# A change to a kernel

A Trainium2 kernel in raw Bass. Each change is traced through the code before it is run; then its result is given, and at the end why.

## The inputs

From the reference program:

~~~python
kernel_name = 'mk_adj_resnorm_d1_adj_r2_208f80'
_drawn_inputs = setup_inputs
def setup_inputs(seed: int=0):
    np.random.seed(seed)
    _w = jnp.asarray
    def _rec_inputs():
        import jax
        import jax.numpy as jnp
        _gk = jax.random.key(seed)
        x = 0.0001732 + 1 * jax.random.normal(jax.random.fold_in(_gk, 1), (5120, 64), jnp.float32)
        _a = jax.random.bernoulli(jax.random.fold_in(_gk, 2), 0.00078125, (5120, 5120))
        _af = _a.astype(jnp.float32)
        _af = _af * jax.random.uniform(jax.random.fold_in(_gk, 3), (5120, 5120), jnp.float32, 0.05, 0.02)
        adj = _af
        return (x, adj)
    x, adj = _rec_inputs()
    def _L0_gnn_setup():
        import jax, jax.numpy as jnp
        import numpy as np
        N_USERS = 2048
        N_ITEMS = 3072
        EMB = 64
        LN_EPS = 1e-05
        key = jax.random.key(seed)
        ks = jax.random.split(key, 10)
        N = N_USERS + N_ITEMS
        ego = jax.random.normal(ks[0], (N, EMB), jnp.float32)
        adj = (jax.random.uniform(ks[1], (N, N), jnp.float32) < 0.01).astype(jnp.float32) * 0.02
        xav = float(np.sqrt(6.0 / (EMB + EMB)))
        W_u = jax.random.uniform(ks[2], (EMB, EMB), jnp.float32, -xav, xav)
        W_i = jax.random.uniform(ks[3], (EMB, EMB), jnp.float32, -xav, xav)
        diag_u = jax.random.uniform(ks[4], (N_USERS,), jnp.float32, 0.99, 1.01)
        diag_i = jax.random.uniform(ks[5], (N_ITEMS,), jnp.float32, 0.99, 1.01)
        par_u = jax.random.uniform(ks[6], (2,), jnp.float32, 0.0, 0.99)
        par_i = jax.random.uniform(ks[7], (2,), jnp.float32, 0.0, 0.99)
        ln_gamma = jnp.ones((EMB,), jnp.float32)
        ln_beta = jnp.zeros((EMB,), jnp.float32)
        return {'ego_embeddings': ego, 'adj': adj, 'W_u': W_u, 'diag_u': diag_u, 'par_u': par_u, 'W_i': W_i, 'diag_i': diag_i, 'par_i': par_i, 'ln_gamma': ln_gamma, 'ln_beta': ln_beta}
    _L0_gnn_all = _L0_gnn_setup()
    _L0_gnn_in = {k: v for k, v in _L0_gnn_all.items() if k in ('W_u', 'diag_u', 'par_u', 'W_i', 'diag_i', 'par_i', 'ln_gamma', 'ln_beta')}
    del _L0_gnn_all
    return {'x': x, 'adj': adj, 'L0_gnn_W_u': _L0_gnn_in['W_u'], 'L0_gnn_diag_u': _L0_gnn_in['diag_u'], 'L0_gnn_par_u': _L0_gnn_in['par_u'], 'L0_gnn_W_i': _L0_gnn_in['W_i'], 'L0_gnn_diag_i': _L0_gnn_in['diag_i'], 'L0_gnn_par_i': _L0_gnn_in['par_i'], 'L0_gnn_ln_gamma': _L0_gnn_in['ln_gamma'], 'L0_gnn_ln_beta': _L0_gnn_in['ln_beta']}
def setup_inputs(seed=0):
    import zlib
    import numpy as np
    out = dict(_drawn_inputs(seed))
    spreads = {'L0_gnn_ln_gamma': (1.0, 0.2), 'L0_gnn_ln_beta': (0.0, 0.1)}
    factors = {'L0_gnn_diag_u': 8.0, 'L0_gnn_W_i': 6.328, 'L0_gnn_diag_i': 8.0}
    for name, (base, spread) in spreads.items():
        noise = np.random.default_rng([zlib.crc32(name.encode()), seed]).standard_normal(out[name].shape)
        drawn = base * np.exp(spread * noise) if base else spread * noise
        out[name] = jnp.asarray(drawn.astype(out[name].dtype))
    for name, factor in factors.items():
        out[name] = (out[name] * factor).astype(out[name].dtype)
    return out
~~~

## The kernel

This version passes the check below.

~~~python
from contextlib import ExitStack
import concourse.bass as bass
from concourse import mybir
F32 = mybir.dt.float32
BF16 = mybir.dt.bfloat16
ALU = mybir.AluOpType
ACT = mybir.ActivationFunctionType
AX_X = mybir.AxisListType.X
P = 128
S = 32
R = P // S
V = 4
QUAD = P * V
BLOCK = 512
M = BLOCK // P
EPS = 1e-5
MOVES = {
    "vector": [(0, 0), (1, 1), (2, 2), (3, 3), (0, 1), (2, 3)],
    "scalar": [(1, 0), (3, 2), (0, 2), (1, 3), (2, 0), (3, 1)],
    "dma": [(0, 3), (1, 2), (2, 1), (3, 0)],
}
def build(nc, x, adj, W_u, diag_u, par_u, W_i, diag_i, par_i, gamma, beta, out):
    N, D = x.shape
    NU = diag_u.shape[0]
    QUADS = N // QUAD
    PAIRS = QUADS // 2
    LAST = PAIRS - 1
    VQ = 2 * LAST
    BLOCKS = N // BLOCK
    UQ = NU // QUAD
    UP = UQ // 2
    G = 2 * V
    assert N % (2 * QUAD) == 0 and N % BLOCK == 0 and NU % (2 * QUAD) == 0 and 2 * D == P
    x_rows = x.rearrange("(q p v) f -> p q v f", p=P, v=V)
    out_rows = out.rearrange("(q p v) f -> p q v f", p=P, v=V)
    adj_rows = adj.rearrange("(q p v) c -> q p v c", p=P, v=V)
    with ExitStack() as ctx:
        def sb(name, shape, dt=F32):
            return ctx.enter_context(nc.sbuf_tensor(name, shape, dt))
        def sem(name):
            return ctx.enter_context(nc.semaphore(name))
        raw = sb("raw", [P, QUADS, V, BLOCK])
        adjT = sb("adjT", [P, QUADS, R, QUAD])
        squares = sb("squares", [P, 2, R, QUAD])
        x_sb = sb("x_sb", [P, QUADS, V, D])
        e_sb = sb("e_sb", [P, QUADS, V, D])
        tT_sb = sb("tT_sb", [P, BLOCK])
        t_sb = sb("t_sb", [P, M, D])
        ident = sb("ident", [P, P])
        centre = sb("centre", [P, 2, D])
        w2 = sb("w2", [P, 2, P])
        zeros = sb("zeros", [P, 512], BF16)
        scale = sb("scale", [P, QUADS, V])
        par = sb("par", [P, 2, 2])
        par01 = sb("par01", [P, 2])
        gb = sb("gb", [P, 2, D])
        eps = sb("eps", [P, 1])
        stat = sb("stat", [P, PAIRS, 7, G])
        xT = adjT[:, 2 * LAST:QUADS, :, :].rearrange("p q i n -> p (q i) n")[:, 0:PAIRS, :]
        yT = e_sb[:, :, :, :].rearrange("p (b q) v f -> p b (q v f)", q=2)
        hT = raw[:, 0:2, :, :].rearrange("p q v c -> p (q v) c")[:, 0:PAIRS, :]
        h_ps = ctx.enter_context(nc.psum_tensor("h_ps", [P, PAIRS, 512], F32))
        t_ps = ctx.enter_context(nc.psum_tensor("t_ps", [P, BLOCK], F32))
        tr_ps = ctx.enter_context(nc.psum_tensor("tr_ps", [P, 2, 512], F32))
        raw_loaded = [sem(f"raw_loaded{q}") for q in range(QUADS)]
        x_loaded = sem("x_loaded")
        w_loaded = sem("w_loaded")
        scale_loaded = sem("scale_loaded")
        gb_loaded = sem("gb_loaded")
        w2_zeroed = sem("w2_zeroed")
        ident_zeroed = sem("ident_zeroed")
        ident_ready = sem("ident_ready")
        centre_set = sem("centre_set")
        centre_ready = sem("centre_ready")
        constants_ready = sem("constants_ready")
        xT_done = sem("xT_done")
        xT_copied = sem("xT_copied")
        yT_done = sem("yT_done")
        yT_copied = sem("yT_copied")
        y_done = sem("y_done")
        y_scaled = sem("y_scaled")
        par_ready = sem("par_ready")
        scale_ready = sem("scale_ready")
        e_ready = sem("e_ready")
        x2_ready = sem("x2_ready")
        quad_gathered = sem("quad_gathered")
        pair_spread = sem("pair_spread")
        quad_squared = sem("quad_squared")
        vector_moved = sem("vector_moved")
        scalar_moved = sem("scalar_moved")
        dma_moved = [sem(f"dma_moved{k}") for k in range(2)]
        tile_turned = sem("tile_turned")
        tile_stored = sem("tile_stored")
        gather_done = sem("gather_done")
        gather_copied = sem("gather_copied")
        t_turned = sem("t_turned")
        t_ready = sem("t_ready")
        hT_copied = sem("hT_copied")
        h_centred = sem("h_centred")
        squared1 = sem("squared1")
        summed1 = sem("summed1")
        rooted1 = sem("rooted1")
        inverted1 = sem("inverted1")
        scaled1 = sem("scaled1")
        times_gamma = sem("times_gamma")
        affine_done = sem("affine_done")
        summed2 = sem("summed2")
        centred2 = sem("centred2")
        squared2 = sem("squared2")
        varied2 = sem("varied2")
        rooted2 = sem("rooted2")
        inverted2 = sem("inverted2")
        out_ready = sem("out_ready")
        out_stored = sem("out_stored")
        block = ctx.enter_context(nc.Block())
        def wait(eng, s, n):
            if not isinstance(n, int) or n > 0:
                eng.wait_ge(s, n)
        def couple(b, c):
            return 2 * b + c // 2, 2 * (c % 2)
        def part(q, k, i, to):
            return squares[S * i:S * i + S, k, to, :], adjT[S * to:S * to + S, q, i, :]
        @block.sync
        def _(sp):
            def load(j, q):
                if q < VQ:
                    wait(sp, quad_squared, (j - 1) * VQ + q + 1)
                else:
                    wait(sp, tile_turned, (j - 1) * G + V * (q - VQ + 1))
                sp.dma_start(raw[:, q, :, :], adj_rows[q, :, :, bass.ds(j * BLOCK, BLOCK)])\
                    .then_inc(raw_loaded[q], 16)
            def move(j, q):
                for i, to in MOVES["dma"]:
                    src, dst = part(q, q % 2, i, to)
                    sp.dma_start(dst, src).then_inc(dma_moved[q % 2], 16)
            sp.dma_start(x_sb[:, :, :, :], x_rows).then_inc(x_loaded, 16)
            sp.wait_ge(w2_zeroed, 1)
            for k, w in enumerate((W_u, W_i)):
                for a in range(2):
                    sp.dma_start(w2[D * a:D * a + D, k, D * a:D * a + D], w).then_inc(w_loaded, 16)
            for q in range(QUADS):
                load(0, q)
            def whole_block(j):
                for q in range(QUADS):
                    load(j + 1, q)
                    if q < VQ:
                        move(j, q)
            whole_block(0)
            with sp.Fori(1, BLOCKS - 1) as j:
                whole_block(j)
            for q in range(VQ):
                sp.wait_ge(quad_squared, (BLOCKS - 1) * VQ + q + 1)
                move(BLOCKS - 1, q)
            for b in range(PAIRS):
                sp.wait_ge(out_ready, b + 1)
                sp.dma_start(out_rows[:, 2 * b:2 * b + 2, :, :], e_sb[:, 2 * b:2 * b + 2, :, :])\
                    .then_inc(out_stored, 16)
            sp.wait_ge(out_stored, 16 * PAIRS)
        @block.gpsimd
        def _(pool):
            nc.gpsimd.memset(ident[:, :], 0.0).then_inc(ident_zeroed, 1)
            nc.gpsimd.memset(w2[:, :, :], 0.0).then_inc(w2_zeroed, 1)
            pool.wait_ge(ident_zeroed, 1)
            nc.gpsimd.affine_select(out=ident[:, :], in_=ident[:, :], compare_op=ALU.not_equal, fill=1.0,
                                    base=0, pattern=[[-1, P]], channel_multiplier=1).then_inc(ident_ready, 1)
            for b in range(PAIRS):
                pool.wait_ge(y_scaled, b + 1)
                s = e_sb[:, 2 * b:2 * b + 2, :, :]
                nc.gpsimd.tensor_tensor(s, s, x_sb[:, 2 * b:2 * b + 2, :, :], ALU.add).then_inc(e_ready, 1)
            for k, g in enumerate((gamma, beta)):
                pool.dma_start(gb[:, k, :], g.partition_broadcast(P)).then_inc(gb_loaded, 16)
            pool.wait_ge(e_ready, PAIRS)
            x2 = x_sb[:, :, :, :].rearrange("p q v f -> p (q v) f")
            nc.gpsimd.tensor_tensor(x2, x2, x2, ALU.add).then_inc(x2_ready, 1)
            pool.wait_ge(gb_loaded, 16 * 2)
            pool.wait_ge(x2_ready, 1)
            nc.gpsimd.tensor_tensor(x2, x2, gb[:, 1:2, :].to_broadcast([P, QUADS * V, D]), ALU.add)\
                .then_inc(x2_ready, 1)
            nc.gpsimd.memset(centre[:, :, :], 0.0).then_inc(centre_set, 1)
            pool.wait_ge(centre_set, 1)
            for a in range(2):
                nc.gpsimd.memset(centre[D * a:D * a + D, a, :], -1.0 / D).then_inc(centre_set, 1)
            pool.wait_ge(centre_set, 3)
            cc = centre[:, :, :].rearrange("p a f -> p (a f)")
            nc.gpsimd.tensor_tensor(cc, cc, ident[:, :], ALU.add).then_inc(centre_ready, 1)
            for b in range(PAIRS):
                pool.wait_ge(scaled1, b + 1)
                if b == 0:
                    pool.wait_ge(x2_ready, 2)
                z = e_sb[:, 2 * b:2 * b + 2, :, :].rearrange("p q v f -> p (q v) f")
                nc.gpsimd.tensor_tensor(z, z, gb[:, 0:1, :].to_broadcast([P, G, D]), ALU.mult).then_inc(times_gamma, 1)
                pool.wait_ge(times_gamma, b + 1)
                nc.gpsimd.tensor_tensor(z, z, x2[:, G * b:G * b + G, :], ALU.add).then_inc(affine_done, 1)
        @block.scalar
        def _(act):
            for k, p in enumerate((par_u, par_i)):
                act.dma_start(par[:, k, :], p.partition_broadcast(P)).then_inc(scale_loaded, 16)
            for a, b, d in ((0, UQ, diag_u), (UQ, QUADS, diag_i)):
                act.dma_start(scale[:, a:b, :], d.rearrange("(q p v) -> p q v", p=P, v=V)).then_inc(scale_loaded, 16)
            for b in range(PAIRS):
                act.wait_ge(xT_done, b + 1)
                nc.scalar.copy(xT[:, b, :], h_ps[:, b, :]).then_inc(xT_copied, 1)
            for b in range(PAIRS):
                act.wait_ge(yT_done, b + 1)
                nc.scalar.copy(yT[:, b, :], h_ps[:, b, :]).then_inc(yT_copied, 1)
            def move(j, q):
                act.wait_ge(quad_squared, j * VQ + q + 1)
                for i, to in MOVES["scalar"]:
                    src, dst = part(q, q % 2, i, to)
                    last = nc.scalar.copy(dst, src)
                last.then_inc(scalar_moved, 1)
            def store(j, u):
                act.wait_ge(tile_turned, j * G + u + 1)
                nc.scalar.copy(adjT[:, VQ + u // V, :, P * (u % V):P * (u % V) + P],
                               tr_ps[:, u % 2, :].rearrange("p (m r) -> p m r", r=P)).then_inc(tile_stored, 1)
            for q in range(VQ):
                move(0, q)
            with act.Fori(1, BLOCKS) as j:
                for u in range(G):
                    store(j - 1, u)
                for q in range(VQ):
                    move(j, q)
            for u in range(G):
                store(BLOCKS - 1, u)
            act.wait_ge(constants_ready, 2)
            def rows(b):
                return e_sb[:, 2 * b:2 * b + 2, :, :].rearrange("p q v f -> p (q v f)")
            def root(b, of, to):
                return nc.scalar.activation(stat[:, b, to, :], stat[:, b, of, :], ACT.Sqrt,
                                            bias=eps[:, :], scale=1.0 / D)
            for n in range(PAIRS + 2):
                if n < PAIRS:
                    act.wait_ge(pair_spread, PAIRS * (BLOCKS - 1) + n + 1)
                    nc.scalar.copy(hT[:, n, :], h_ps[:, n, :]).then_inc(hT_copied, 1)
                    act.wait_ge(h_centred, n + 1)
                    nc.scalar.activation(rows(n), h_ps[:, n, :], ACT.Square).then_inc(squared1, 1)
                    act.wait_ge(summed1, n + 1)
                    root(n, 0, 1).then_inc(rooted1, 1)
                if 0 <= n - 1 < PAIRS:
                    act.wait_ge(centred2, n)
                    nc.scalar.activation(h_ps[:, n - 1, :], rows(n - 1), ACT.Square).then_inc(squared2, 1)
                if 0 <= n - 2:
                    act.wait_ge(varied2, n - 1)
                    root(n - 2, 4, 5).then_inc(rooted2, 1)
        @block.vector
        def _(dve):
            nc.vector.memset(zeros[:, :], 0.0).then_inc(constants_ready, 1)
            nc.vector.memset(eps[:, :], EPS).then_inc(constants_ready, 1)
            dve.wait_ge(scale_loaded, 16 * 4)
            nc.vector.tensor_tensor(par01[:, :], par[:, :, 0], par[:, :, 1], ALU.mult).then_inc(par_ready, 1)
            dve.wait_ge(par_ready, 1)
            for k, (a, b) in enumerate(((0, UQ), (UQ, QUADS))):
                nc.vector.tensor_scalar(scale[:, a:b, :], scale[:, a:b, :], par01[:, k:k + 1], None,
                                        ALU.mult).then_inc(scale_ready, 1)
            dve.wait_ge(scale_ready, 2)
            for b in range(PAIRS):
                dve.wait_ge(y_done, b + 1)
                s = scale[:, 2 * b:2 * b + 2, :].rearrange("p q v -> p (q v)").unsqueeze(2).to_broadcast([P, G, D])
                nc.vector.tensor_tensor(e_sb[:, 2 * b:2 * b + 2, :, :].rearrange("p q v f -> p (q v) f"),
                                        h_ps[:, b, :].rearrange("p (g f) -> p g f", f=D), s,
                                        ALU.mult).then_inc(y_scaled, 1)
            def square(j, q):
                k = q % 2
                dve.wait_ge(raw_loaded[q], 16 * (j + 1))
                if isinstance(j, int) and j == 0:
                    dve.wait_ge(quad_gathered, q + 1)
                elif k == 0:
                    dve.wait_ge(pair_spread, (j - 1) * PAIRS + q // 2 + 1)
                n = j * VQ + q - 1
                wait(dve, vector_moved, n)
                wait(dve, scalar_moved, n)
                wait(dve, dma_moved[k], 16 * len(MOVES["dma"]) * (j * (VQ // 2) + q // 2))
                nc.vector.transpose(squares[:, k, :, :].rearrange("p t (a r) -> p a t r", r=S),
                                    raw[:, q, :, :].rearrange("p v (m t c) -> p (v m) t c", t=R, c=S))\
                    .then_inc(quad_squared, 1)
            def move(j, q):
                dve.wait_ge(quad_squared, j * VQ + q + 1)
                for i, to in MOVES["vector"]:
                    src, dst = part(q, q % 2, i, to)
                    last = nc.vector.tensor_copy(dst, src)
                last.then_inc(vector_moved, 1)
            def finish_t(j):
                dve.wait_ge(gather_done, j + 1)
                nc.vector.tensor_copy(tT_sb[:, :], t_ps[:, :]).then_inc(gather_copied, 1)
                for half in range(2):
                    dve.wait_ge(t_turned, 2 * j + half + 1)
                    nc.vector.tensor_reduce(
                        t_sb[:, 2 * half:2 * half + 2, :],
                        tr_ps[:, half, 0:2 * P].rearrange("p (m s f) -> p m f s", m=2, s=2),
                        AX_X, ALU.add).then_inc(t_ready, 1)
            def whole_block(j):
                for q in range(VQ):
                    square(j, q)
                    move(j, q)
                finish_t(j)
            whole_block(0)
            with dve.Fori(1, BLOCKS) as j:
                whole_block(j)
            def over_row(b, k):
                return stat[:, b, k, :].unsqueeze(2).to_broadcast([P, G, D])
            def bank(b):
                return h_ps[:, b, :].rearrange("p (g f) -> p g f", f=D)
            def rows(b):
                return e_sb[:, 2 * b:2 * b + 2, :, :].rearrange("p q v f -> p (q v) f")
            def first_norm(b):
                dve.wait_ge(squared1, b + 1)
                nc.vector.tensor_reduce(stat[:, b, 0, :], rows(b), AX_X, ALU.add).then_inc(summed1, 1)
                dve.wait_ge(rooted1, b + 1)
                nc.vector.reciprocal(stat[:, b, 2, :], stat[:, b, 1, :]).then_inc(inverted1, 1)
                dve.wait_ge(inverted1, b + 1)
                nc.vector.tensor_tensor(rows(b), bank(b), over_row(b, 2), ALU.mult).then_inc(scaled1, 1)
            def second_mean(b):
                dve.wait_ge(affine_done, b + 1)
                nc.vector.tensor_reduce(stat[:, b, 3, :], rows(b), AX_X, ALU.add).then_inc(summed2, 1)
                dve.wait_ge(summed2, b + 1)
                nc.vector.scalar_tensor_tensor(rows(b), over_row(b, 3), -1.0 / D, rows(b), ALU.mult, ALU.add)\
                    .then_inc(centred2, 1)
            def second_norm(b):
                dve.wait_ge(squared2, b + 1)
                nc.vector.tensor_reduce(stat[:, b, 4, :], bank(b), AX_X, ALU.add).then_inc(varied2, 1)
                dve.wait_ge(rooted2, b + 1)
                nc.vector.reciprocal(stat[:, b, 6, :], stat[:, b, 5, :]).then_inc(inverted2, 1)
                dve.wait_ge(inverted2, b + 1)
                nc.vector.tensor_tensor(rows(b), rows(b), over_row(b, 6), ALU.mult).then_inc(out_ready, 1)
            for n in range(PAIRS + 2):
                if n < PAIRS:
                    first_norm(n)
                if 0 <= n - 1 < PAIRS:
                    second_mean(n - 1)
                if 0 <= n - 2:
                    second_norm(n - 2)
        @block.tensor
        def _(pe):
            pe.wait_ge(ident_ready, 1)
            pe.wait_ge(x_loaded, 16)
            for b in range(PAIRS):
                for c in range(4):
                    q, v = couple(b, c)
                    last = nc.tensor.transpose(h_ps[:, b, P * c:P * c + P],
                                               x_sb[:, q, v:v + 2, :].rearrange("p v f -> p (v f)"), ident[:, :])
                last.then_inc(xT_done, 1)
            pe.wait_ge(w_loaded, 16 * 4)
            for b in range(PAIRS):
                pe.wait_ge(xT_copied, b + 1)
                nc.tensor.matmul(h_ps[:, b, :], w2[:, 0 if b < UP else 1, :], xT[:, b, :],
                                 start=True, stop=True).then_inc(yT_done, 1)
            for b in range(PAIRS):
                pe.wait_ge(yT_copied, b + 1)
                for c in range(4):
                    last = nc.tensor.transpose(h_ps[:, b, P * c:P * c + P], yT[:, b, P * c:P * c + P], ident[:, :])
                last.then_inc(y_done, 1)
            def gather(j, b, c):
                q, v = couple(b, c)
                if c % 2 == 0:
                    pe.wait_ge(raw_loaded[q], 16 * (j + 1))
                for k in range(2):
                    last = nc.tensor.matmul(t_ps[D * k:D * k + D, :], e_sb[:, q, v + k, :], raw[:, q, v + k, :],
                                            start=(b == 0 and c == 0), stop=(b == LAST and c == 3))
                if b == LAST and c == 3:
                    last.then_inc(gather_done, 1)
                elif c % 2 == 1 and b < LAST and isinstance(j, int):
                    last.then_inc(quad_gathered, 1)
            def turn_tile(j, u):
                if u >= 2:
                    pe.wait_ge(tile_stored, j * G + u - 1)
                for m in range(M):
                    last = nc.tensor.transpose(tr_ps[:, u % 2, P * m:P * m + P],
                                               raw[:, VQ + u // V, u % V, P * m:P * m + P], ident[:, :])
                last.then_inc(tile_turned, 1)
            def turn_t(j, half):
                if half == 0:
                    pe.wait_ge(gather_copied, j + 1)
                pe.wait_ge(tile_stored, j * G + half + 1)
                for m in range(2):
                    last = nc.tensor.transpose(tr_ps[:, half, P * m:P * m + P],
                                               tT_sb[:, P * (2 * half + m):P * (2 * half + m + 1)], ident[:, :])
                last.then_inc(t_turned, 1)
            def spread(j, b, m):
                if m == 0 and b < LAST:
                    pe.wait_ge(vector_moved, j * VQ + 2 * b + 2)
                    pe.wait_ge(scalar_moved, j * VQ + 2 * b + 2)
                    for k in range(2):
                        pe.wait_ge(dma_moved[k], 16 * len(MOVES["dma"]) * (j * (VQ // 2) + b + 1))
                if m == 0 and b == LAST:
                    pe.wait_ge(tile_stored, (j + 1) * G)
                for k in range(2):
                    if b < LAST:
                        cols = adjT[:, 2 * b + k, :, :].rearrange("p i (v m r) -> p m v i r", v=V, m=M)[:, m, :, :, :]
                    else:
                        cols = adjT[:, 2 * b + k, m, :]
                    last = nc.tensor.matmul(h_ps[D * k:D * k + D, b, :], t_sb[:, m, :], cols,
                                            start=False, stop=(m == M - 1), skip_group_check=True)
                if m == M - 1:
                    last.then_inc(pair_spread, 1)
            def turn_over(j, more):
                def gather_more(c):
                    if more:
                        gather(j + 1, 0, c)
                turn_tile(j, 0)
                turn_tile(j, 1)
                turn_t(j, 0)
                turn_t(j, 1)
                gather_more(0)
                for half in range(2):
                    pe.wait_ge(t_ready, 2 * j + half + 1)
                    turn_tile(j, 2 + half)
                gather_more(1)
                turn_tile(j, 4)
                spread(j, 0, 0)
                turn_tile(j, 5)
                gather_more(2)
                spread(j, 0, 1)
                turn_tile(j, 6)
                gather_more(3)
                spread(j, 0, 2)
                turn_tile(j, 7)
                spread(j, 0, 3)
            for b in range(PAIRS):
                pe.wait_ge(e_ready, b + 1)
                for c in range(4):
                    gather(0, b, c)
            pe.wait_ge(constants_ready, 2)
            for b in range(PAIRS):
                nc.tensor.matmul(h_ps[:, b, :], zeros[:, 0:P], zeros[:, :], start=True, stop=True)
            with pe.Fori(1, BLOCKS) as j:
                turn_over(j - 1, True)
                for b in range(1, PAIRS):
                    for c in range(4):
                        gather(j, b, c)
                        spread(j - 1, b, c)
            def centre_h(b):
                if b == 0:
                    pe.wait_ge(centre_ready, 1)
                pe.wait_ge(hT_copied, b + 1)
                rows = h_ps[:, b, :].rearrange("p (s v f) -> p v s f", s=2, v=V)
                for v in range(V):
                    last = nc.tensor.matmul(rows[:, v, :, :], hT[:, b, P * v:P * v + P], centre[:, :, :],
                                            start=True, stop=True)
                last.then_inc(h_centred, 1)
            turn_over(BLOCKS - 1, False)
            for b in range(1, PAIRS):
                for m in range(M):
                    spread(BLOCKS - 1, b, m)
                centre_h(b - 1)
            centre_h(LAST)
_NAMES = ["x", "adj", "L0_gnn_W_u", "L0_gnn_diag_u", "L0_gnn_par_u", "L0_gnn_W_i", "L0_gnn_diag_i",
          "L0_gnn_par_i", "L0_gnn_ln_gamma", "L0_gnn_ln_beta"]
def kernel(**inputs):
    import numpy as np
    import concourse.bacc as bacc
    from concourse.bass_utils import run_bass_kernel_spmd
    nc = bacc.Bacc("TRN2", target_bir_lowering=False, num_devices=1)
    arrays, args = {}, []
    for name in _NAMES:
        a = np.ascontiguousarray(inputs[name])
        arrays[f"in_{name}"] = a
        args.append(nc.dram_tensor(f"in_{name}", a.shape, mybir.dt.from_np(a.dtype), kind="ExternalInput").ap())
    out = nc.dram_tensor("out_0", inputs["x"].shape, F32, kind="ExternalOutput").ap()
    build(nc, *args, out)
    r = run_bass_kernel_spmd(nc, [arrays], core_ids=[0])
    return r.results[0]["out_0"]
~~~

## The check

Each version is built for the chip and then run in the instruction-level simulator with its race detector on. The run must end, and the outputs must be finite and agree with the reference within bounds. A version can fail by a data race, a semaphore race, a deadlock, NaN or inf, wrong values, a read of memory that it has not written, or a refusal by the build. The simulator fills memory that was never written with NaN and refuses most reads of bytes that still belong to an earlier tile. The race detector takes semaphore waits and drains, with what follows from them, as order. Queue order serves between TensorE's matmuls and transposes, except in the row-tile case below; on another engine it does not order a compute instruction's write after an earlier compute instruction's read, whatever the distance. It also counts as data races, when nothing orders them, two engines on one PSUM bank and 32-partition quadrant, reads included; two matmuls from different row tiles of one tiling mode into one bank and quadrant; and two Pool instructions in which different Q7 cores both read or both write the same 16 partitions, the cores being counted from each operand's start partition. A wait on an engine's compute instruction covers its earlier compute instructions. Most reads of SBUF or PSUM bytes last written under another tensor's name are refused, padding included.

## Change 1, to the kernel above

~~~diff
--- before.py
+++ after.py
@@ -14,6 +14,7 @@
 BLOCK = 512
 M = BLOCK // P
 EPS = 1e-5
+T_AFTER = 5
 MOVES = {
     "vector": [(0, 0), (1, 1), (2, 2), (3, 3), (0, 1), (2, 3)],
     "scalar": [(1, 0), (3, 2), (0, 2), (1, 3), (2, 0), (3, 1)],
@@ -292,7 +293,8 @@
                 for q in range(VQ):
                     square(j, q)
                     move(j, q)
-                finish_t(j)
+                    if q == T_AFTER:
+                        finish_t(j)
             whole_block(0)
             with dve.Fori(1, BLOCKS) as j:
                 whole_block(j)
~~~

### Trace

1. The diff, by hunk.
   - Hunk 1 adds the module constant `T_AFTER = 5`. No buffer is touched.
   - Hunk 2 moves `finish_t(j)` in VectorE's `whole_block` from after the q loop to inside it, after `square(j, 5)` and `move(j, 5)`. It touches `t_ps`, `tT_sb`, `tr_ps`, `t_sb` and the semaphores `gather_done`, `gather_copied`, `t_turned`, `t_ready`. Indirectly it touches whatever the later `square` and `move` feed: `quad_squared` and `vector_moved`.

2. Sizes. N = 5120 and QUAD = 512, so QUADS = 10, PAIRS = 5, LAST = 4, VQ = 8, BLOCKS = 10 and G = 8. The q loop runs 0 to 7, so `q == T_AFTER` holds exactly once per block. `finish_t` still runs ten times, and the `gather_copied` and `t_ready` totals are unchanged. VectorE's new order in a block is squares and moves 0 to 5, then `finish_t`, then squares and moves 6 and 7.

3. Can VectorE pass its first wait in `finish_t(0)`, `dve.wait_ge(gather_done, j + 1)` with value 1?
   - PE issues `gather(0, b, c)` for all b and c, each needing `raw_loaded[q]` at 16 and `e_ready`.
   - SP's `load(0, q)` computes thresholds -8+q+1 for q < 8, and -8+4 and -8+8 for q = 8 and 9. All are at most 0, so `wait` drops them and all ten loads go out.
   - `e_ready` comes from Pool after `y_scaled`, which VectorE produced before its blocks.
   - Nothing here needs `quad_squared` 7 or 8, so `gather_done` reaches 1. VectorE then copies `t_ps` to `tT_sb` and raises `gather_copied` to 1.

4. Next wait: `dve.wait_ge(t_turned, 2 * j + half + 1)`, value 1 for j = 0, half 0. The increment is on the last transpose of `turn_t(0, 0)`.
   - PE passes `constants_ready` 2, issues the zero matmuls and enters `turn_over(0, True)`.
   - `turn_tile(0, 0)` and `turn_tile(0, 1)` have u < 2 and take no `tile_stored` wait, so `tile_turned` reaches 2.
   - `turn_t(0, 0)` waits `gather_copied` 1, which is met, then `pe.wait_ge(tile_stored, j * G + half + 1)`, value 1.

5. Who raises `tile_stored` to 1? Only ScalarE's `store(0, 0)`. ScalarE's program has `for q in range(VQ): move(0, q)` first, and only then the Fori whose first trip issues `store(0, u)`. So `store(0, 0)` sits behind `move(0, 6)` and `move(0, 7)` in ScalarE's stream. The Trainium skill's PSUM page calls that queue strict FIFO, so the store cannot pass them.

6. Can `move(0, 6)` on ScalarE proceed? It begins with `act.wait_ge(quad_squared, j * VQ + q + 1)`, value 7. The only increment of `quad_squared` is VectorE's transpose in `square`, one each. When VectorE stands in `finish_t(0)` it has issued squares 0 to 5, so the count is 6. Square 6 lies after `finish_t(0)` in VectorE's own stream.

7. The chain therefore closes. VectorE waits `t_turned` 1. PE waits `tile_stored` 1 before that transpose. ScalarE waits `quad_squared` 7 before that store. VectorE would issue the seventh square only after `t_turned`. No other instruction increments any of these three semaphores, so timing cannot open the cycle. In the old order all eight squares came before `finish_t(0)`, so ScalarE could finish its moves and reach the store.

8. Do squares 0 to 5 themselves get through?
   - `square(0, q)` waits `quad_gathered` q+1. PE gives 8 of these in the first gathers (b < LAST, odd c).
   - `square(0, 5)` has n = 4 for the threshold 0*8+5-1, so `vector_moved` and `scalar_moved` are awaited at 4. Its `dma_moved[1]` wait is 16*4*2 = 128.
   - SP's `whole_block(0)` issues `load(1, q)` after `quad_squared` q+1 and then `move(0, q)`, so moves 1 and 3 are issued once squares 1 and 3 are done, which gives 128.
   VectorE reaches `finish_t(0)` without obstruction.

9. Is there an earlier race on the way? The early `tensor_copy` reads `t_ps` after `gather_done`, the final accumulating matmul. `tT_sb` has no earlier reader in block 0. `t_sb` is not written before the stall. The `tr_ps` reduce is never reached. ScalarE holds no read of the `t_ps` bank, and VectorE's `squares` work is already issued under unchanged waits. Nothing fails before the stall.

10. A middle trip, j = 4, would have the same shape: `t_turned` 9 needs `tile_stored` 33, behind ScalarE's wait for `quad_squared` 39 while VectorE stands at 38. The first block already stops. The forecast is a deadlock in block 0 on every schedule, with VectorE, PE and ScalarE waiting on each other, and SP stuck at `load(1, 6)` on `quad_squared` 7.

Verdict before the run: it deadlocks (chance of passing: 2 in 100).

### Result

The version deadlocked.

~~~text
DeadlockException: Deadlock detected!
simulate(): machine quiescent with 23 timeline(s) still parked — deadlock:
  core 0 I-105: parked on SemWait { wait: SyncWait { sync_type: semaphore, id: 132, ant_name: Some("quad_squared"), wait_mode: sem_ge_imm, wait_value: Some(7), wait_reg: None }, receive_overhead_ns: 0 }
  core 0 I-1125: parked on SemWait { wait: SyncWait { sync_type: semaphore, id: 138, ant_name: Some("tile_stored"), wait_mode: sem_ge_reg, wait_value: None, wait_reg: Some("PE_tmp_1122") }, receive_overhead_ns: 29 }
  core 0 I-322: parked on SemWait { wait: SyncWait { sync_type: semaphore, id: 149, ant_name: Some("scaled1"), wait_mode: sem_ge_imm, wait_value: Some(1), wait_reg: None }, receive_overhead_ns: 8 }
  core 0 I-411: parked on SemWait { wait: SyncWait { sync_type: semaphore, id: 132, ant_name: Some("quad_squared"), wait_mode: sem_ge_imm, wait_value: Some(7), wait_reg: None }, receive_overhead_ns: 8 }
[cut]
~~~

## Trying a fix

Step 7 found this: the two parks on `quad_squared` at 7 and the PE park on `tile_stored` are its cycle. Both `store(j, 0)` and `store(j, 1)` must precede ScalarE's `move(j, 6)`, because `turn_t` needs one per half. Moving them keeps VectorE's early `finish_t`.

~~~diff
--- before.py
+++ after.py
@@ -215,12 +215,16 @@
                 nc.scalar.copy(adjT[:, VQ + u // V, :, P * (u % V):P * (u % V) + P],
                                tr_ps[:, u % 2, :].rearrange("p (m r) -> p m r", r=P)).then_inc(tile_stored, 1)
-            for q in range(VQ):
-                move(0, q)
-            with act.Fori(1, BLOCKS) as j:
-                for u in range(G):
-                    store(j - 1, u)
+            def moves(j):
                 for q in range(VQ):
                     move(j, q)
-            for u in range(G):
+                    if q == T_AFTER:
+                        for u in range(2):
+                            store(j, u)
+            moves(0)
+            with act.Fori(1, BLOCKS) as j:
+                for u in range(2, G):
+                    store(j - 1, u)
+                moves(j)
+            for u in range(2, G):
                 store(BLOCKS - 1, u)
             act.wait_ge(constants_ready, 2)
~~~

Tiles 0 and 1 need only PE's finished gathers and the previous block's spreads, so both stores release `turn_t`, then VectorE reaches squares 6 and 7. Stores still run in u order, eight per block, so `tile_stored` thresholds hold. The early `t_sb` write waits `t_turned`, which follows the last `spread(j - 1, 4, 3)`, and `tr_ps` reads stay separated by `tile_stored` and `t_ready`. The remaining risk is an overlooked cycle in a middle block. Chance of passing: 93 in 100.

The patched version passed the check.

The run confirms that no wait ring is left and that outputs agree; it was not run on a chip. The patch cures the fault, but ScalarE's moves 6 and 7 now wait behind two stores, so behind PE's gathers of that block. Issuing `turn_t` before the tiles, with their waits recast, is another, untested place. The try's "the two parks on `quad_squared` at 7" overstates the cycle: only ScalarE's belongs to it; the other, likely SP's, is downstream. The printed lines show no park on `t_turned`: VectorE's link of the ring is read from the code, since the rest of the message is cut.

## Why change 1 failed

The deciding rule comes from the code: each engine's program runs in order, and these waits form a ring. In the passing kernel the same PE and ScalarE lines were safe because all eight squares preceded `finish_t`. The Trainium skill's overview page gives each engine its own instruction stream, synchronized only through semaphores, so a chip would hang too. That is not run.

The trace in hindsight. The forecast of a deadlock in block 0 was right, and steps 5 to 7 decided it. The failing run stopped in block 0, so step 10's trip j = 4 was not reached. The trace named no second fault, and the patched version's pass shows none behind the first.

To carry over. When a wait-bearing helper is moved earlier in one engine's loop, follow its waits through the other engines' program order. Check that no increment it needs sits behind a wait on work the moving engine now issues later.
